# A change to a kernel

A Trainium2 kernel in raw Bass. Each change is traced through the code before it is run; then its result is given, and at the end why.

## The inputs

From the reference program:

~~~python
kernel_name = 'mk_adaln_attn_ffn_d2_seqx_r8_b4e510'
~~~

The reference program's inputs, by name, type and shape:

~~~text
x: float32 [4, 256, 256]
fside_BxSxS_0: float32 [4, 256, 256]
cond_512: float32 [4, 64]
L0_cond_w: float32 [256]
L0_cond_u: float32 [256]
L0_attn_Wq: float32 [256, 256]
L0_attn_bq: float32 [256]
L0_attn_Wk: float32 [256, 256]
L0_attn_bk: float32 [256]
L0_attn_Wv: float32 [256, 256]
L0_attn_bv: float32 [256]
L0_attn_Wo: float32 [256, 256]
L0_attn_bo: float32 [256]
L0_cond2_w: float32 [256]
L0_cond2_u: float32 [256]
L0_ffn_weight: bfloat16 [256, 256]
L1_cond_w: float32 [256]
L1_cond_u: float32 [256]
L1_attn_w_project: float32 [768, 256]
L1_attn_w_out: float32 [256, 256]
L1_cond2_w: float32 [256]
L1_cond2_u: float32 [256]
L1_ffn_wg_router: float32 [32, 256]
L1_ffn_w_gate: float32 [32, 256, 176]
L1_ffn_w_up: float32 [32, 256, 176]
L1_ffn_w_down: float32 [32, 176, 256]
L1_ffn_ws_gate: float32 [256, 352]
L1_ffn_ws_up: float32 [256, 352]
L1_ffn_ws_down: float32 [352, 256]
~~~

## The kernel

This version passes the check below. Parts that the changes do not touch are left out, as marked.

~~~python
from contextlib import ExitStack
import concourse.bass as bass
from concourse import mybir
P = 128
F32 = mybir.dt.float32
F32R = mybir.dt.float32r
BF16 = mybir.dt.bfloat16
I32 = mybir.dt.int32
U32 = mybir.dt.uint32
ACT = mybir.ActivationFunctionType
ALU = mybir.AluOpType
AX = mybir.AxisListType
B, T, C, TD = 4, 256, 256, 64
TOK = B * T
NC = C // P
NT = TOK // P
HEADS, HD = 16, 16
SLOT = 32
HPT = P // SLOT
QUADS = HEADS // HPT
CONDS = 4
HI, LO = 0, 1
PRODUCTS = ((HI, HI), (HI, LO), (LO, HI))
E, TOPK, F, FS = 32, 6, 176, 352
CAP = 2 * (TOK * TOPK // E)
CT = CAP // P
GT = T // P
GROUPS = NT // GT
ROWS = E * CAP
GU = 3 * P
FR = F - P
FH = P // 2
FST = -(-FS // P)
RINGE = 4
LEFT = C
WEIGHTS = C + 1
RW = C + 1 + E
E4M3_MAX = 448.0
V_W, V_U = 0, CONDS * NC
V_BQ, V_BK = 2 * CONDS * NC, 2 * CONDS * NC + NC
V_BO, V_BV = V_BK + NC, V_BK + 2 * NC
V_MASK = V_BV + NC
V_N = V_MASK + 2
def build(nc, A, out):
    ctx = ExitStack()
    with ctx:
        def sb(name, shape, dt=F32):
            return ctx.enter_context(nc.sbuf_tensor(name, shape, dt))
        def ps(name, shape, dt=F32):
            return ctx.enter_context(nc.psum_tensor(name, shape, dt))
        sems = {}
        def sem(name):
            if name not in sems:
                sems[name] = ctx.enter_context(nc.semaphore(name))
            return sems[name]
# ... lines 56 to 94 left out
        S = ps("S", [P, HPT, 512])
        TB = ps("TB", [P, 2, 512])
        PJ = ps("PJ", [P, 512])
        OB = ps("OB", [P, 512])
# ... lines 99 to 132 left out
        sg = sb("sg", [P, 2, 512])
        early = ExitStack()
        def sb_early(name, shape, dt=F32):
            return early.enter_context(nc.sbuf_tensor(name, shape, dt))
# ... lines 137 to 139 left out
        both = sb_early("both", [P, 2, NC, T])
# ... lines 141 to 149 left out
        hidden_f = sb("hidden_f", [P, 2, 2, CAP])
        x_tok = sb("x_tok", [P, NT, RW])
        def over(t, lo, *shape):
            names = "abcd"[:len(t.shape) - 1]
            flat = t[tuple([slice(None)] * len(t.shape))].rearrange(f"p {' '.join(names)} -> p ({' '.join(names)})")
            n = 1
            for d in shape:
                n *= d
            names = "abcd"[:len(shape)]
            return flat[:, lo:lo + n].rearrange(f"p ({' '.join(names)}) -> p {' '.join(names)}",
                                                **dict(zip(names, shape)))
        w8f = over(c_all, 0, NC, C)
        w8m = over(c_all, NC * C, NC, C)
        chosen = over(prob, 0, NT, TOPK, E)
        base = over(side, 0, NT, C)
        xg = over(ratio, 0, RINGE, CT, RW)
        wgu = over(ek, 0, RINGE, NC, GU)
        wd = over(x8m, 0, RINGE, 2, C)
        sil = over(ek, 3072, 2, CAP)
        ye_sb = over(sig, 0, 2, CT, C)
        xe_rows = nc.dram_tensor("xe_rows", [ROWS, RW], F32).ap()
        odd_out = nc.dram_tensor("odd_out", [TOK, C], F32).ap()
        block = ctx.enter_context(nc.Block())
        SPL = T // P
        HALVES = ((0, slice(0, P)), (1, slice(P, 3 * P)))
        def ratio_of(L, b, u):
            r = 2 * b + u // 2
            if L and r == 2 * B - 1:
                return None
            i, bb = (0, r + 1) if r < B - 1 else (1, r - B + 1) if r < 2 * B - 1 else (2, 0)
            n = 1 + r + 2 * B * L
            return i + 2 * L, bb, n, n % 2
        Q_MIN, DEN_SCALE = 2.0 ** -33, 2.0 ** -24
        SCORING, PLACING = 13, 6
        def settle(eng, who):
            eng.sem_inc(sem(f"settled_{who}"), 1)
        def fast(ap):
            return ap.bitcast(F32R)
        def tok(b):
            return bass.ds(b * T, T)
        def flat(ap):
            return ap.rearrange("p c t -> p (c t)")
        def ratio_at(i, b):
            return ratio[:, i // 2, :, tok(b)] if i % 2 else ratio[:, 1, :, tok(B - 1)]
        def by_batch(t):
            return t[:, :, T:].rearrange("p c (b t) -> p b c t", t=T)
        def ek_of(kv, b):
            return ek[:, kv, bass.ds(b, 1), :, :].rearrange("p b c t -> p (b c t)")
        @block.sync
        def _(eng):
# ... lines 200 to 211 left out
            for n, t in (("w_router", w_router), ("ws_gu", ws_gu), ("ws_d", ws_d), ("tri", tri_b), ("ones", ones_b),
                         ("expert_of", expert_of), ("left", left)):
                eng.dma_start(t[tuple([slice(None)] * len(t.shape))], A[n]).then_inc(sem("moe_in"), 16)
            eng.wait_ge(sem("zeros_made"), 1)
            n = 4
# ... lines 217 to 222 left out
            def load_weights(e, j, first):
                if not first:
                    eng.wait_ge(sem("wgu_low"), e - RINGE + 1)
                eng.dma_start(wgu[:, j, :, :], A["wgu"][bass.ds(e, 1)].rearrange("e p k n -> (e p) k n"))\
                   .then_inc(sem(f"wgu_in{j}"), 16)
                if not first:
                    eng.wait_ge(sem("down_mm"), e - RINGE + 1)
                eng.dma_start(wd[:, j, :, :], A["wd"][bass.ds(e, 1)].rearrange("e p k n -> (e p) k n"))\
                   .then_inc(sem(f"wd_in{j}"), 16)
            def load_rows(e, j, first):
                if not first:
                    eng.wait_ge(sem("y_to"), 2 * (e - RINGE + 1))
                    eng.wait_ge(sem("x_turned"), NC * (e - RINGE + 1))
                eng.dma_start(xg[:, j, :, :], xe_rows[bass.ds(e * CAP, CAP), :].rearrange("(t p) c -> p t c", p=P))\
                   .then_inc(sem(f"xg_in{j}"), 16)
            eng.wait_ge(sem("c3_made"), B)
            for j in range(RINGE):
                load_weights(j, j, True)
            eng.wait_ge(sem("scattered"), 16 * NT * TOPK)
            for j in range(RINGE):
                load_rows(j, j, True)
            for t in range(NT):
                eng.wait_ge(sem("base_made"), t + 1)
                eng.dma_start(out[t * P:(t + 1) * P, :], base[:, t, :]).then_inc(sem("base_stored"), 16)
            with eng.Fori(0, E // RINGE - 1, 1) as g:
                for j in range(RINGE):
                    load_rows((g + 1) * RINGE + j, j, False)
                    load_weights((g + 1) * RINGE + j, j, False)
            eng.wait_ge(sem("added_0"), 16 * CT * (E // 2))
            eng.wait_ge(sem("merged"), 16)
        @block.gpsimd
        def _(eng):
# ... lines 255 to 287 left out
            def add(e, j, g):
                eng.wait_ge(sem("y_out"), e + 1)
                if not (isinstance(e, int) and e < 2):
                    eng.wait_ge(sem(f"added_{j % 2}"), 16 * CT * (g * (RINGE // 2) + j // 2))
                settle(eng, "pool")
                for t in range(CT):
                    eng.indirect_dma_start((out, odd_out)[j % 2], bass.IndirectOffsetOnAxis(y_token[:, j, t:t + 1], 0),
                                           ye_sb[:, j % 2, t, :], None, bounds_check=TOK - 1, oob_is_err=False,
                                           compute_op=ALU.add).then_inc(sem(f"added_{j % 2}"), 16)
            eng.wait_ge(sem("base_stored"), 16 * NT)
            def group(g):
                for j in range(RINGE):
                    add(g * RINGE + j, j, g)
# ... lines 301 to 303 left out
            for j in range(2):
                eng.wait_ge(sem(f"added_{j}"), 16 * CT * (E // 2))
            eng.dma_start(out.rearrange("(p r) c -> p (r c)", p=P), odd_out.rearrange("(p r) c -> p (r c)", p=P),
                          max_dma_last_dim=4096, accum_op=ALU.add).then_inc(sem("merged"), 16)
        @block.scalar
        def _(eng):
# ... lines 310 to 320 left out
            def spread_decay(i, b, n, buf):
                if not (isinstance(n, int) and n < 2):
                    eng.wait_ge(sem("backward"), 2 * (n - 1))
                for c in range(NC):
                    ins = eng.activation(decay_t[:, buf, c * T:(c + 1) * T], inner[:, :], ACT.Copy,
                                         scale=decay[:, i * NC + c, bass.ds(b, 1)])
                ins.then_inc(sem("decay_spread"), 1)
            def bonus_exp(i, b, n, buf):
                eng.wait_ge(sem("bonus_arg"), n + 1)
                for c in range(NC):
                    ins = eng.activation(eu[:, buf, 0, c, :], eu[:, buf, 1, c, :], ACT.Exp,
                                         bias=neg_ln_q[:, i * NC + c, bass.ds(b, 1)])
                ins.then_inc(sem("bonus_exp"), 1)
            def inverse(n):
                eng.wait_ge(sem("den_capped"), n + 1)
                eng.activation(rden[:, 1, :, :], rden[:, 0, :, :], ACT.Ln).then_inc(sem("den_ln"), 1)
                eng.wait_ge(sem("den_ln"), n + 1)
                eng.activation(rden[:, 1, :, :], rden[:, 1, :, :], ACT.Exp, scale=-1.0).then_inc(sem("den_inv"), 1)
# ... lines 339 to 350 left out
            def exps(L, v):
                eng.wait_ge(sem(f"turned_score_{L}"), v + 1)
                if v >= 2:
                    eng.wait_ge(sem(f"pv_{L}"), v - 1)
                eng.activation(prob[:, v % 2, :, :], S[:, :, 0:3 * P], ACT.Exp).then_inc(sem(f"exp_{L}"), 1)
            def neg_out(L, v):
                eng.wait_ge(sem(f"neg_mm_{L}"), v + 1)
                if v >= 2:
                    eng.wait_ge(sem(f"turned_score_{L}"), v - 1)
                eng.activation(neg_rows[:, v % 2, :], TB[:, 0, 0:T], ACT.Copy).then_inc(sem(f"neg_out_{L}"), 1)
            def totals_inverse(L, b, c):
                eng.wait_ge(sem(f"pv_{L}"), b * QUADS + 2 * c + 2)
                eng.activation(den_o[:, 0, :], TB[:, 1, 0:T], ACT.Ln).then_inc(sem("total_ln"), 1)
                eng.wait_ge(sem("total_ln"), NC * (B * L + b) + c + 1)
                eng.activation(den_o[:, 0, :], den_o[:, 0, :], ACT.Exp, scale=-1.0).then_inc(sem("total_inv"), 1)
            def o_out(L, b, c):
                eng.wait_ge(sem("o_scaled"), NC * (B * L + b) + c + 1)
                if c == 0 and b:
                    eng.wait_ge(sem(f"y_mm_{L}"), b)
                bias = vec[:, V_BV + c:V_BV + c + 1] if L == 0 else 0.0
                eng.activation(o_sb[:, c, :], o_neg[:, :], ACT.Identity, bias=bias, scale=-1.0)\
                   .then_inc(sem(f"o_out_{L}"), 1)
            def q_out(L, b):
                eng.wait_ge(sem(f"q_mm_{L}"), b + 1)
                eng.wait_ge(sem("bq_masked"), 1)
                if b >= 2:
                    eng.wait_ge(sem(f"turned_score_{L}"), QUADS * (b - 1))
                for c in range(NC):
                    for par in range(2):
                        bias = bq_masked[:, c, par:par + 1] if L == 0 else 0.0
                        ins = eng.activation(q_sb[:, b % 2, 2 * c + par, :], PJ[:, c * T:(c + 1) * T], ACT.Identity,
                                             bias=bias, scale=vec[:, V_MASK + par:V_MASK + par + 1])
                ins.then_inc(sem(f"q_out_{L}"), 1)
            def k_out(L, b):
                eng.wait_ge(sem(f"k_mm_{L}"), b + 1)
                if b >= 2:
                    eng.wait_ge(sem(f"turned_score_{L}"), QUADS * (b - 1))
                for c in range(NC):
                    bias = vec[:, V_BK + c:V_BK + c + 1] if L == 0 else 0.0
                    ins = eng.activation(k_sb[:, b % 2, c, :], PJ[:, c * T:(c + 1) * T], ACT.Identity, bias=bias)
                ins.then_inc(sem(f"k_out_{L}"), 1)
            def v_out(L, b):
                eng.wait_ge(sem(f"v_mm_{L}"), b + 1)
                eng.wait_ge(sem("v_zeroed"), 1)
                if b >= 2:
                    eng.wait_ge(sem(f"pv_{L}"), QUADS * (b - 1))
                for par in range(2):
                    ins = eng.activation(v_sb[:, b % 2, :, par::2, par * HD:(par + 1) * HD],
                                         PJ[:, :].rearrange("p (t h d) -> p t h d", t=SPL, h=HEADS)[:, :, par::2, :],
                                         ACT.Copy)
                ins.then_inc(sem(f"v_out_{L}"), 1)
            def sigmoid_x(L, b):
                eng.wait_ge(sem(f"x_res_{L}"), b + 1)
                eng.activation(sig[:, :, tok(b)], x[:, :, tok(b)], ACT.Sigmoid).then_inc(sem(f"sig_{L}"), 1)
# ... lines 405 to 451 left out
            eng.wait_ge(sem("scale_ab"), 1)
            for b in range(B + 1):
                if b < B:
                    eng.wait_ge(sem("lin8_mm"), b + 1)
                    eng.activation(y8[:, :, tok(b)], S[:, b, :].rearrange("p (c t) -> p c t", c=NC), ACT.Copy,
                                   scale=scale_ab[:, 0:1]).then_inc(sem("y8_made"), 1)
                if b:
                    sigmoid_x(8, b - 1)
            eng.preload_act_table_set("natural_log_exp_and_others")
            attention(1)
            for b in range(B):
                sigmoid_x(1, b)
            for q in range(GROUPS):
                tiles = slice(q * GT, (q + 1) * GT)
                eng.wait_ge(sem("logit_made"), q + 1)
                eng.activation(score[:, tiles, :], logit[:, tiles, :], ACT.Exp).then_inc(sem("score_exp"), 1)
                for t in range(q * GT, (q + 1) * GT):
                    eng.wait_ge(sem("x_tok_mm"), t + 1)
                    eng.activation(x_tok[:, t, 0:C], TB[:, t % 2, 0:C], ACT.Copy).then_inc(sem("x_tok_made"), 1)
            for n in range(TOK // 512 * FST):
                rows = slice(0, min(P, FS - n % FST * P))
                eng.wait_ge(sem("shared_mm"), n + 1)
                if n >= 2:
                    eng.wait_ge(sem("shared_h"), n - 1)
                eng.activation(sg[rows, n % 2, :], S[rows, n % 2 * 2, :], ACT.Silu).then_inc(sem("shared_silu"), 1)
                if n % FST == FST - 1:
                    for t in range(n // FST * 4, n // FST * 4 + 4):
                        eng.wait_ge(sem("base_mm"), t + 1)
                        eng.activation(base[:, t, :], TB[:, t % 2, 0:C], ACT.Copy).then_inc(sem("base_made"), 1)
            def silu(e, j, first):
                eng.wait_ge(sem("gu_mm"), e + 1)
                if not (first and j < 2):
                    eng.wait_ge(sem("h_made"), 2 * (e - 1))
                eng.activation(sil[:, j % 2, :], S[:, 0, 0:CAP], ACT.Silu).then_inc(sem("silu_made"), 1)
                eng.activation(sg[FH:, j % 2, 0:CAP], S[0:FH, 2, 0:CAP], ACT.Silu).then_inc(sem("silu_made"), 1)
            def rows_high(e, j):
                for k in range(NC):
                    eng.wait_ge(sem("x_turned"), NC * e + k + 1)
                    eng.activation(fast(xgT[:, j % 2, HI, k, :]), TB[:, k, 0:CAP], ACT.Copy).then_inc(sem("x_hi"), 1)
            def y_out(e, j, g):
                eng.wait_ge(sem("down_mm"), e + 1)
                eng.wait_ge(sem("y_to"), 2 * e + 2)
                if not (isinstance(e, int) and e < 2):
                    eng.wait_ge(sem(f"added_{j % 2}"), 16 * CT * (g * (RINGE // 2) + j // 2))
                for t in range(CT):
                    src = PJ[:, t * C:(t + 1) * C] if t < 2 else OB[:, 0:C]
                    ins = eng.activation(ye_sb[:, j % 2, t, :], src, ACT.Copy, scale=y_weight[:, j, t:t + 1])
                ins.then_inc(sem("y_out"), 1)
            rows_high(0, 0)
            def group(g, first, last):
                for j in range(RINGE):
                    e = g * RINGE + j
                    if not (last and j == RINGE - 1):
                        rows_high(e + 1, j + 1)
                    silu(e, j, first)
                    if not (first and j == 0):
                        y_out(e - 1, (j - 1) % RINGE, g if j else g - 1)
            group(0, True, False)
            with eng.Fori(1, E // RINGE - 1, 1) as g:
                group(g, False, False)
            group(E // RINGE - 1, False, True)
            y_out(E - 1, RINGE - 1, E // RINGE - 1)
        @block.tensor
        def _(eng):
            def project(b, w, n_out):
                for c in range(NC):
                    for k in range(NC):
                        ins = eng.matmul(PJ[:, c * T:(c + 1) * T], w[:, k, c * P:(c + 1) * P], cst[:, b % 2, k, :],
                                         start=k == 0, stop=k == NC - 1)
                ins.then_inc(sem(n_out), 1)
            def q_mm(L, b):
                if b == 0:
                    eng.wait_ge(sem(f"w{L}_in"), 64)
                    if L:
                        eng.wait_ge(sem("c_ready_1"), 1)
                    else:
                        eng.wait_ge(sem("ratio_made"), 1)
                else:
                    eng.wait_ge(sem("ratio_made"), b + 1 + 2 * B * L)
                    eng.wait_ge(sem(f"v_out_{L}"), b)
                project(b, wq[L], f"q_mm_{L}")
            def k_mm(L, b):
                eng.wait_ge(sem(f"q_out_{L}"), b + 1)
                project(b, wk[L], f"k_mm_{L}")
            def v_mm(L, b):
                eng.wait_ge(sem(f"k_out_{L}"), b + 1)
                if b >= 2:
                    eng.wait_ge(sem(f"x_res_{L}"), b - 1)
                for t in range(SPL):
                    for k in range(NC):
                        ins = eng.matmul(PJ[:, t * C:(t + 1) * C], cst[:, b % 2, k, t * P:(t + 1) * P], wv[L][:, k, :],
                                         start=k == 0, stop=k == NC - 1)
                ins.then_inc(sem(f"v_mm_{L}"), 1)
            def y_mm(L, b):
                eng.wait_ge(sem(f"o_out_{L}"), NC * (b + 1))
                if b == B - 1:
                    eng.wait_ge(sem(f"x_res_{L}"), b)
                else:
                    eng.wait_ge(sem(f"k_out_{L}" if b < B - 2 else f"v_out_{L}"), min(b + 3, B))
                for c in range(NC):
                    for k in range(NC):
                        ins = eng.matmul(PJ[:, c * T:(c + 1) * T], wo[L][:, k, c * P:(c + 1) * P], o_sb[:, k, :],
                                         start=k == 0, stop=k == NC - 1)
                ins.then_inc(sem(f"y_mm_{L}"), 1)
            def scores(L, v):
# ... lines 557 to 561 left out
                for i in range(HPT):
                    eng.matmul(S[:, i, 0:3 * P], ident_b[:, :], causal_b[:, 0, :], start=True, stop=False)
                for st, cols in HALVES:
                    for i in range(HPT):
                        rows = slice(i * SLOT, (i + 1) * SLOT)
                        ins = eng.matmul(S[:, i, cols], q_sb[rows, b % 2, u, st * P:(st + 1) * P],
                                         k_sb[rows, b % 2, u // 2, 0:P * (st + 1)], start=False, stop=st == 1)
                ins.then_inc(sem(f"score_{L}"), 1)
            def turned_scores(L, v):
# ... lines 571 to 573 left out
                for i in range(HPT):
                    eng.matmul(S[:, i, 0:3 * P], ident_b[:, :], causal_b[:, 1, :], start=True, stop=False)
                for kt, (q_cols, cols) in enumerate(((slice(0, T), slice(0, T)), (slice(P, T), slice(T, 3 * P)))):
                    for i in range(HPT):
                        rows = slice(i * SLOT, (i + 1) * SLOT)
                        eng.matmul(S[:, i, cols], k_sb[rows, b % 2, u // 2, kt * P:(kt + 1) * P],
                                   q_sb[rows, b % 2, u, q_cols], start=False, stop=False)
                    for i in range(HPT):
                        rows = slice(i * SLOT, (i + 1) * SLOT)
                        ins = eng.matmul(S[:, i, cols], pick[rows, :], neg_rows[rows, v % 2, q_cols], start=False,
                                         stop=kt == 1)
                ins.then_inc(sem(f"turned_score_{L}"), 1)
            def neg_mm(L, v):
                eng.wait_ge(sem(f"max_{L}"), v + 1)
                if v:
                    eng.wait_ge(sem(f"neg_out_{L}"), v)
                for st in range(T // P):
                    ins = eng.matmul(TB[:, 0, st * P:(st + 1) * P], negmax[:, v % 2, st, :, :].rearrange("p i s -> p (i s)"),
                                     ident[:, :], start=True, stop=True)
                ins.then_inc(sem(f"neg_mm_{L}"), 1)
            def pv(L, v):
# ... lines 595 to 601 left out
                eng.wait_ge(sem(f"exp_{L}"), v + 1)
                for dst, w in ((OB, None), (TB[:, 1, :], ones_p)):
                    for half, q_cols, p_cols in ((0, slice(0, T), slice(0, T)), (1, slice(P, T), slice(T, 3 * P))):
                        for i in range(HPT):
                            head = HEADS // NC * c + 2 * i + par
                            lhs = ones_p[:, par, :] if w is not None else v_sb[:, b % 2, half, head, :]
                            ins = eng.matmul(dst[i * SLOT:(i + 1) * SLOT, q_cols], lhs, prob[:, v % 2, i, p_cols],
                                             start=half == 0 and par == 0, stop=half == 1 and par == 1)
                ins.then_inc(sem(f"pv_{L}"), 1)
# ... lines 611 to 654 left out
            def logits(q):
                eng.wait_ge(sem("c3_made"), q + 1)
                if q:
                    eng.wait_ge(sem("logit_made"), q)
                else:
                    eng.wait_ge(sem("x_res_1"), B)
                for t in range(q * GT, (q + 1) * GT):
                    for k in range(NC):
                        ins = eng.matmul(PJ[:, t * E:(t + 1) * E], c_all[:, k, t * P:(t + 1) * P], w_router[:, k, :],
                                         start=k == 0, stop=k == NC - 1)
                ins.then_inc(sem("logit_mm"), 1)
# ... lines 666 to 671 left out
            def places(q):
                eng.wait_ge(sem("mask_made"), q + 1)
                if q:
                    eng.wait_ge(sem("placing"), PLACING * (q - 1) + 1)
                t, cols = q * GT, slice(q * GT * E, (q + 1) * GT * E)
                eng.matmul(OB[:, cols], tri_b[:, :], mask_b[:, t:t + GT, :].rearrange("p t e -> p (t e)"),
                           start=True, stop=False)
                for before in range(t):
                    eng.matmul(OB[:, cols], ones_b[:, :], mask_b[:, before:before + 1, :].broadcast_to([P, GT, E]),
                               start=False, stop=False)
                for n in range(1, GT):
                    ins = eng.matmul(OB[:, (t + n) * E:(t + GT) * E], ones_b[:, :],
                                     mask_b[:, t + n - 1:t + n, :].broadcast_to([P, GT - n, E]), start=False,
                                     stop=n == GT - 1)
                ins.then_inc(sem("place_mm"), 1)
            def shared_in(n):
                h, f = n // FST, n % FST
                rows = min(P, FS - f * P)
                if n >= 2:
                    eng.wait_ge(sem("shared_h"), n - 1)
                for gu in range(2):
                    for k in range(NC):
                        ins = eng.matmul(S[0:rows, n % 2 * 2 + gu, :], ws_gu[:, k, gu, f * P:f * P + rows],
                                         c_all[:, k, h * 512:(h + 1) * 512], start=k == 0, stop=k == NC - 1)
                ins.then_inc(sem("shared_mm"), 1)
            def shared_out(h):
                for t in range(4 * h, 4 * h + 4):
                    if t >= 2:
                        eng.wait_ge(sem("base_made"), t - 1)
                    else:
                        eng.wait_ge(sem("x_tok_made"), NT)
                    for k in range(NC):
                        eng.matmul(TB[:, t % 2, k * P:(k + 1) * P], x[:, k, t * P:(t + 1) * P], ident[:, :],
                                   start=k == 0, stop=False, skip_group_check=True)
                    eng.wait_ge(sem("shared_h"), FST * (h + 1))
                    for f in range(FST):
                        rows = min(P, FS - f * P)
                        ins = eng.matmul(TB[:, t % 2, 0:C], hs[0:rows, f, (t - 4 * h) * P:(t - 4 * h + 1) * P],
                                         ws_d[0:rows, f, :], start=False, stop=f == FST - 1, skip_group_check=True)
                    ins.then_inc(sem("base_mm"), 1)
            logits(0)
            for q in range(1, GROUPS):
                logits(q)
                places(q - 1)
            shared_in(0)
            places(GROUPS - 1)
            shared_in(1)
            shared_in(2)
            shared_out(0)
            for n in range(FST, 2 * FST):
                shared_in(n)
            shared_out(1)
            def turn_rows(e, j, g, first):
                eng.wait_ge(sem(f"xg_in{j % RINGE}"), 16 * (g + 1))
                for k in range(NC):
                    if first:
                        eng.wait_ge(sem("base_made"), NT)
                    else:
                        eng.wait_ge(sem("x_lo"), NC * (e - 1) + k + 1)
                    for t in range(CT):
                        ins = eng.transpose(TB[:, k, t * P:(t + 1) * P], xg[:, j % RINGE, t, k * P:(k + 1) * P],
                                            ident[:, :])
                    ins.then_inc(sem("x_turned"), 1)
            def gate_up(e, j, first):
                eng.wait_ge(sem("wgu_low"), e + 1)
                eng.wait_ge(sem("x_lo"), NC * (e + 1))
                if not first:
                    eng.wait_ge(sem("h_made"), 2 * e)
                else:
                    eng.wait_ge(sem("shared_h"), 2 * FST)
                for m in range(3):
                    n = 0
                    for k in range(NC):
                        for a, b in PRODUCTS:
                            ins = eng.matmul(S[:, m, 0:CAP], fast(wgu_s[:, j % 2, a, k, m * P:(m + 1) * P]),
                                             fast(xgT[:, j % 2, b, k, :]), start=n == 0, stop=n == NC * len(PRODUCTS) - 1)
                            n += 1
                ins.then_inc(sem("gu_mm"), 1)
            def down(e, j, g, first):
                eng.wait_ge(sem(f"wd_in{j}"), 16 * (g + 1))
                eng.wait_ge(sem("h_made"), 2 * e + 2)
                if not first:
                    eng.wait_ge(sem("y_out"), e)
                for t in range(CT):
                    dst = PJ[:, t * C:(t + 1) * C] if t < 2 else OB[:, 0:C]
                    for part in range(2):
                        ins = eng.matmul(dst, hidden_f[:, j % 2, part, t * P:(t + 1) * P], wd[:, j % RINGE, part, :],
                                         start=part == 0, stop=part == 1)
                ins.then_inc(sem("down_mm"), 1)
            turn_rows(0, 0, 0, True)
            def group(g, first, last):
                for j in range(RINGE):
                    e = g * RINGE + j
                    if not (last and j == RINGE - 1):
                        turn_rows(e + 1, j + 1, g + (j + 1) // RINGE, False)
                    gate_up(e, j, first and j == 0)
                    if not (first and j == 0):
                        down(e - 1, (j - 1) % RINGE, g if j else g - 1, first and j == 1)
            group(0, True, False)
            with eng.Fori(1, E // RINGE - 1, 1) as g:
                group(g, False, False)
            group(E // RINGE - 1, False, True)
            down(E - 1, RINGE - 1, E // RINGE - 1, False)
        @block.vector
        def _(eng):
            eng.wait_ge(sem("cond_in"), 16)
            eng.tensor_reduce(tf[:, :], cond[:, :, :], AX.X, ALU.add).then_inc(sem("tf_sum"), 1)
            eng.wait_ge(sem("side_in"), 16)
            eng.wait_ge(sem("vec_in"), 16)
            eng.tensor_scalar(ek[:, 1, 0, :, :], side[:, :, 0:T], 30.0, None, ALU.min).then_inc(sem("k_capped"), 1)
            eng.wait_ge(sem("tf_made"), 1)
            eng.tensor_scalar(half_tf[:, :], tf[:, :], 0.5, 0.5, ALU.mult, ALU.add).then_inc(sem("tf_parts"), 1)
            eng.tensor_scalar(neg_out_tf[:, :], tf[:, :], -0.2 * DEN_SCALE, -0.8 * DEN_SCALE, ALU.mult, ALU.add).then_inc(sem("tf_parts"), 1)
            eng.wait_ge(sem("dw_made"), 1)
            eng.wait_ge(sem("tf_parts"), 2)
            eng.tensor_tensor(decay[:, :, :], dw[:, :].rearrange("p (n o) -> p n o", o=1).broadcast_to([P, CONDS * NC, B]),
                              half_tf[:, :].rearrange("p (o b) -> p o b", o=1).broadcast_to([P, CONDS * NC, B]), ALU.mult)\
               .then_inc(sem("decay_made"), 1)
            eng.wait_ge(sem("decay_made"), 1)
            eng.tensor_scalar(decay_p[:, :, :], decay[:, :, :], 1.0, None, ALU.add).then_inc(sem("decay_parts"), 1)
            eng.tensor_scalar(decay_m[:, :, :], decay[:, :, :], -1.0, 1.0, ALU.mult, ALU.add).then_inc(sem("decay_parts"), 1)
            eng.wait_ge(sem("decay_parts"), 2)
            eng.tensor_tensor(decay_q[:, :, :], decay_p[:, :, :], decay_m[:, :, :], ALU.mult).then_inc(sem("decay_q"), 1)
            eng.wait_ge(sem("decay_q"), 1)
            eng.tensor_scalar(decay_qg[:, :, :], decay_q[:, :, :], Q_MIN, None, ALU.max).then_inc(sem("decay_qg"), 1)
            eng.wait_ge(sem("decay_qg"), 1)
            eng.reciprocal(inv_q[:, :, :], decay_qg[:, :, :]).then_inc(sem("inv_q"), 1)
            def bonus_arg(i, b, n, buf):
                if not (isinstance(n, int) and n < 2):
                    eng.wait_ge(sem("num_made"), n - 1)
                for c in range(NC):
                    ins = eng.tensor_scalar(eu[:, buf, 1, c, :], side[:, c, tok(b)],
                                            vec[:, V_U + i * NC + c:V_U + i * NC + c + 1], 30.0, ALU.add, ALU.min)
                ins.then_inc(sem("bonus_arg"), 1)
            def scan_forward(i, b, n, buf, kv):
                if kv == 0:
                    eng.wait_ge(sem("decay_spread"), n + 1)
                eng.tensor_tensor_scan(flat(fwd[:, kv, :, :]), decay_t[:, buf, 0:NC * T], ek_of(kv, b), 0.0,
                                       ALU.mult, ALU.add).then_inc(sem("forward"), 1)
                eng.wait_ge(sem("forward"), 2 * n + kv + 1)
                eng.tensor_tensor(fwd[:, kv, :, T - 1:T], fwd[:, kv, :, T - 1:T],
                                  inv_q[:, i * NC:(i + 1) * NC, bass.ds(b, 1)], ALU.mult).then_inc(sem("scaled"), 1)
            def scan_backward(n, buf, kv):
                eng.wait_ge(sem("scaled"), 2 * n + kv + 1)
                if kv and not (isinstance(n, int) and n == 0):
                    eng.wait_ge(sem("num_made"), n)
                eng.tensor_tensor_scan(flat(both[:, kv, :, :])[:, ::-1], decay_t[:, buf, NC * T:0:-1],
                                       flat(fwd[:, kv, :, :])[:, ::-1], 0.0,
                                       ALU.mult, ALU.add).then_inc(sem("backward"), 1)
            def denominator(i, b, n, buf):
                eng.wait_ge(sem("backward"), 2 * n + 1)
                eng.wait_ge(sem("bonus_exp"), n + 1)
                eng.tensor_tensor(nd[:, 0, :, :], both[:, 0, :, :], eu[:, buf, 0, :, :], ALU.add)\
                   .then_inc(sem("den_made"), 1)
                eng.wait_ge(sem("den_made"), n + 1)
                for c in range(NC):
                    ins = eng.tensor_scalar(rden[:, 0, c, :], nd[:, 0, c, :], den_cap[:, i * NC + c, bass.ds(b, 1)],
                                            DEN_SCALE, ALU.max, ALU.mult)
                ins.then_inc(sem("den_capped"), 1)
            def numerator(b, n, buf):
                eng.wait_ge(sem("bonus_exp"), n + 1)
                eng.tensor_tensor(eu[:, buf, 1, :, :], eu[:, buf, 0, :, :], side[:, :, tok(b)], ALU.mult)\
                   .then_inc(sem("bonus_made"), 1)
                eng.wait_ge(sem("bonus_made"), n + 1)
                eng.wait_ge(sem("backward"), 2 * n + 2)
                eng.tensor_tensor(nd[:, 1, :, :], both[:, 1, :, :], eu[:, buf, 1, :, :], ALU.add)\
                   .then_inc(sem("num_made"), 1)
            def refine(n):
                eng.wait_ge(sem("den_inv"), n + 1)
                eng.tensor_tensor(nd[:, 0, :, :], rden[:, 0, :, :], rden[:, 1, :, :], ALU.mult).then_inc(sem("newton"), 1)
                eng.wait_ge(sem("newton"), 2 * n + 1)
                eng.scalar_tensor_tensor(rden[:, 0, :, :], nd[:, 0, :, :], 2.0, rden[:, 1, :, :], ALU.subtract, ALU.mult)\
                   .then_inc(sem("newton"), 1)
            def make_ratio(i, b, n):
                eng.wait_ge(sem("newton"), 2 * n + 2)
                eng.wait_ge(sem("num_made"), n + 1)
                eng.tensor_tensor(ratio_at(i, b), rden[:, 0, :, :], nd[:, 1, :, :], ALU.mult)\
                   .then_inc(sem("ratio_made"), 1)
            def gate(b, n, sigmoid, nsig):
                eng.wait_ge(sem(sigmoid), nsig)
                eng.wait_ge(sem("newton"), 2 * n + 2)
                eng.scalar_tensor_tensor(rden[:, 1, :, :], sig[:, :, tok(b)], neg_out_tf[:, bass.ds(b, 1)],
                                         rden[:, 0, :, :], ALU.mult, ALU.mult).then_inc(sem("gated"), 1)
            def next_input(L, b, n, ngate):
                eng.wait_ge(sem("gated"), ngate)
                eng.wait_ge(sem("num_made"), n + 1)
                if b >= 2:
                    eng.wait_ge(sem(f"v_mm_{L}"), b - 1)
                eng.tensor_tensor(cst[:, b % 2, :, :], rden[:, 1, :, :], nd[:, 1, :, :], ALU.mult)\
                   .then_inc(sem("ratio_made"), 1)
            def apply(dst, i, b, done, sigmoid, nsig, nratio):
                eng.wait_ge(sem(sigmoid), nsig)
                eng.wait_ge(sem("ratio_made"), nratio)
                eng.scalar_tensor_tensor(dst, sig[:, :, tok(b)], neg_out_tf[:, bass.ds(b, 1)],
                                         ratio_at(i, b), ALU.mult, ALU.mult).then_inc(sem(done), 1)
            bonus_arg(0, 0, 0, 0)
# ... lines 868 to 897 left out
            eng.wait_ge(sem("w8_in"), 16)
            eng.tensor_reduce(amax_w[:, :], w8raw[:, :, :], AX.XY, ALU.max, apply_absolute_value=True)\
               .then_inc(sem("amax_w"), 1)
            eng.wait_ge(sem("ek_made"), 2)
            def condition(L, b):
                apply(c_all[:, :, tok(b)], 1 + 2 * L, b, ("c8_made", "c3_made")[L], f"sig_{L}", b + 1, 2 * B * (L + 1))
                if L == 0:
                    eng.wait_ge(sem("c8_made"), b + 1)
                    eng.tensor_reduce(amax_x[:, 0, b:b + 1], c_all[:, :, tok(b)], AX.XY, ALU.max,
                                      apply_absolute_value=True).then_inc(sem("amax_x"), 1)
            def maxima(L, v):
                eng.wait_ge(sem(f"score_{L}"), v + 1)
                eng.wait_ge(sem("negmax_zeroed"), 1)
                if v >= 2:
                    eng.wait_ge(sem(f"neg_mm_{L}"), v - 1)
                for st, cols in HALVES:
                    ins = eng.tensor_reduce(negmax[:, v % 2, st, :, 0], S[:, :, cols], AX.X, ALU.max, negate=True)
                ins.then_inc(sem(f"max_{L}"), 1)
            def scale_o(L, b, c):
                chunk = NC * (B * L + b) + c
                eng.wait_ge(sem("total_inv"), chunk + 1)
                eng.tensor_tensor(den_o[:, 1, :], TB[:, 1, 0:T], den_o[:, 0, :], ALU.mult).then_inc(sem("total_refined"), 1)
                eng.wait_ge(sem("total_refined"), 2 * chunk + 1)
                eng.scalar_tensor_tensor(den_o[:, 1, :], den_o[:, 1, :], 2.0, den_o[:, 0, :], ALU.subtract, ALU.mult)\
                   .then_inc(sem("total_refined"), 1)
                eng.wait_ge(sem("total_refined"), 2 * chunk + 2)
                if chunk:
                    eng.wait_ge(sem(f"o_out_{L}"), NC * b + c) if NC * b + c else eng.wait_ge(sem("o_out_0"), NC * B)
                eng.tensor_tensor(o_neg[:, :], OB[:, 0:T], den_o[:, 1, :], ALU.mult).then_inc(sem("o_scaled"), 1)
            def residual(L, b):
                eng.wait_ge(sem(f"y_mm_{L}"), b + 1)
                for c in range(NC):
                    bias = vec[:, V_BO + c:V_BO + c + 1] if L == 0 else 0.0
                    ins = eng.scalar_tensor_tensor(x[:, c, tok(b)], PJ[:, c * T:(c + 1) * T], bias,
                                                   x[:, c, tok(b)], ALU.add, ALU.add)
                ins.then_inc(sem(f"x_res_{L}"), 1)
            def quantise(dst, v, m, name, count):
                eng.tensor_scalar(m.bitcast(I32), v.bitcast(I32), 0x7F800000, None, ALU.bitwise_and)\
                   .then_inc(sem(name), 1)
                eng.wait_ge(sem(name), count + 1)
                eng.tensor_scalar(m, m, 2.0 ** -6, 1.5 * 2.0 ** 20, ALU.max, ALU.mult).then_inc(sem(name), 1)
                eng.wait_ge(sem(name), count + 2)
                eng.tensor_tensor(v, v, m, ALU.add).then_inc(sem(name), 1)
                eng.wait_ge(sem(name), count + 3)
                eng.tensor_tensor(dst, v, m, ALU.subtract).then_inc(sem(name + "_done"), 1)
            def scale_of(j, gsem):
                eng.wait_ge(sem(gsem), 1)
                eng.tensor_scalar(scale8[:, j:j + 1], gmax[:, j:j + 1], 1.0 / E4M3_MAX, 1e-12, ALU.mult, ALU.max)\
                   .then_inc(sem("scale8"), 1)
                eng.wait_ge(sem("scale8"), 2 - j)
                eng.reciprocal(inv8[:, j:j + 1], scale8[:, j:j + 1]).then_inc(sem("inv8"), 1)
                eng.wait_ge(sem("inv8"), 2 - j)
            def quantise_weight():
                scale_of(1, "gmax_w")
                eng.tensor_scalar(w8f[:, :, :], w8raw[:, :, :], inv8[:, 1:2], None, ALU.mult).then_inc(sem("w8q"), 1)
                eng.wait_ge(sem("w8q"), 1)
                quantise(w8[:, :, :], w8f[:, :, :], w8m[:, :, :], "w8q", 1)
            def attention(L):
# ... lines 956 to 958 left out
                for b in range(B):
                    for u in range(QUADS):
# ... lines 961 to 974 left out
                        if ratio_now:
                            i, bb, n, buf = ratio_now
                            if u % 2 == 0:
                                denominator(i, bb, n, buf)
                            else:
                                scan_forward(i, bb, n, buf, 1)
                                scan_backward(n, buf, 1)
                                numerator(bb, n, buf)
                                refine(n)
                                if i == 2 * L and bb:
                                    gate(bb, n, *(("sig_made", 1), ("sig_8", bb + 1))[L])
                                    next_input(L, bb, n, bb + 1 if L == 0 else B + bb)
                                else:
                                    make_ratio(i, bb, n)
                scale_o(L, B - 1, 1)
# ... lines 990 to 1003 left out
            attention(1)
            lg = PJ[:, 0:NT * E].rearrange("p (t e) -> p t e", t=NT)
            def along(v, n):
                return v.rearrange("p (t o) -> p t o", o=1).broadcast_to([P, GT, n])
            def choose(q):
                tiles, at = range(q * GT, (q + 1) * GT), SCORING * q
                g = slice(q * GT, (q + 1) * GT)
                eng.wait_ge(sem("logit_mm"), q + 1)
                eng.tensor_reduce(logit_max[:, g], lg[:, g, :], AX.X, ALU.max).then_inc(sem("scoring"), 1)
# ... lines 1013 to 1056 left out
            def place_group(q):
                g, at = slice(q * GT, (q + 1) * GT), PLACING * q
                eng.wait_ge(sem("place_mm"), q + 1)
                for t in range(q * GT, (q + 1) * GT):
                    ins = eng.tensor_tensor(chosen[:, t, :, :], chosen[:, t, :, :],
                                            OB[:, t * E:(t + 1) * E].rearrange("p (o e) -> p o e", o=1)
                                            .broadcast_to([P, TOPK, E]), ALU.mult)
                ins.then_inc(sem("placing"), 1)
                eng.wait_ge(sem("placing"), at + 1)
                eng.tensor_reduce(place[:, g, :], chosen[:, g, :, :], AX.X, ALU.add).then_inc(sem("placing"), 1)
                eng.wait_ge(sem("placing"), at + 2)
                eng.tensor_scalar(valid[:, g, :], place[:, g, :], float(CAP), None, ALU.is_lt).then_inc(sem("placing"), 1)
                eng.wait_ge(sem("placing"), at + 3)
                eng.tensor_tensor(slot[:, 0, g, :], place[:, g, :], valid[:, g, :], ALU.mult).then_inc(sem("placing"), 1)
                eng.tensor_scalar(slot[:, 2, g, :], valid[:, g, :], -float(ROWS), float(ROWS), ALU.mult, ALU.add)\
                   .then_inc(sem("placing"), 1)
                eng.wait_ge(sem("placing"), at + 5)
                eng.scalar_tensor_tensor(slot[:, 1, g, :], top_ef[:, g, 0:TOPK], float(CAP), slot[:, 0, g, :],
                                         ALU.mult, ALU.add).then_inc(sem("placing"), 1)
                eng.wait_ge(sem("placing"), at + PLACING)
                eng.tensor_tensor(slot_i[:, g, :], slot[:, 1, g, :], slot[:, 2, g, :], ALU.add)\
                   .then_inc(sem("slots_made"), 1)
            choose(0)
            for q in range(1, GROUPS):
                choose(q)
                place_group(q - 1)
            place_group(GROUPS - 1)
            for n in range(TOK // 512 * FST):
                rows = slice(0, min(P, FS - n % FST * P))
                eng.wait_ge(sem("shared_silu"), n + 1)
                if n >= FST:
                    eng.wait_ge(sem("base_mm"), 4)
                eng.tensor_tensor(hs[rows, n % FST, :], sg[rows, n % 2, :], S[rows, n % 2 * 2 + 1, :], ALU.mult)\
                   .then_inc(sem("shared_h"), 1)
            def weights_split(e, j, g):
                eng.wait_ge(sem(f"wgu_in{j}"), 16 * (g + 1))
                if not (isinstance(e, int) and e < 2):
                    eng.wait_ge(sem("gu_mm"), e - 1)
                eng.tensor_copy(fast(wgu_s[:, j % 2, HI, :, :]), wgu[:, j, :, :]).then_inc(sem("w_hi"), 1)
                eng.wait_ge(sem("w_hi"), e + 1)
                eng.tensor_tensor(fast(wgu_s[:, j % 2, LO, :, :]), wgu[:, j, :, :], wgu_s[:, j % 2, HI, :, :],
                                  ALU.subtract).then_inc(sem("wgu_low"), 1)
            def send_to(e, j, g):
                eng.wait_ge(sem(f"xg_in{j}"), 16 * (g + 1))
                if not (isinstance(e, int) and e < RINGE):
                    eng.wait_ge(sem(f"added_{j % 2}"), 16 * CT * ((g - 1) * (RINGE // 2) + j // 2 + 1))
                eng.tensor_scalar(y_token[:, j, :], xg[:, j, :, LEFT], -1.0, float(TOK), ALU.mult, ALU.add)\
                   .then_inc(sem("y_to"), 1)
                eng.tensor_copy(y_weight[:, j, :].rearrange("p (t o) -> p t o", o=1), xg[:, j, :, bass.ds(e + WEIGHTS, 1)])\
                   .then_inc(sem("y_to"), 1)
            def rows_low(e, j):
                for k in range(NC):
                    eng.wait_ge(sem("x_hi"), NC * e + k + 1)
                    eng.tensor_tensor(fast(xgT[:, j % 2, LO, k, :]), TB[:, k, 0:CAP], xgT[:, j % 2, HI, k, :], ALU.subtract)\
                       .then_inc(sem("x_lo"), 1)
            def hidden(e, j):
                if not (isinstance(e, int) and e < 2):
                    eng.wait_ge(sem("down_mm"), e - 1)
                eng.wait_ge(sem("silu_made"), 2 * e + 1)
                eng.tensor_tensor(hidden_f[:, j % 2, 0, :], sil[:, j % 2, :], S[:, 1, 0:CAP], ALU.mult)\
                   .then_inc(sem("h_made"), 1)
                eng.wait_ge(sem("silu_made"), 2 * e + 2)
                eng.tensor_tensor(hidden_f[FH:, j % 2, 1, :], sg[FH:, j % 2, 0:CAP], S[FH:, 2, 0:CAP],
                                  ALU.mult).then_inc(sem("h_made"), 1)
            for j in range(2):
                eng.memset(hidden_f[0:FH, j, 1, :], 0.0).then_inc(sem("h_padded"), 1)
            eng.wait_ge(sem("h_padded"), 2)
            weights_split(0, 0, 0)
            weights_split(1, 1, 0)
            send_to(0, 0, 0)
            rows_low(0, 0)
            def group(g, first, last):
                for j in range(RINGE):
                    e = g * RINGE + j
                    final = last and j == RINGE - 1
                    if not final:
                        rows_low(e + 1, j + 1)
                    hidden(e, j)
                    if not (last and j >= RINGE - 2):
                        weights_split(e + 2, (j + 2) % RINGE, g + (j + 2) // RINGE)
                    if not final:
                        send_to(e + 1, (j + 1) % RINGE, g + (j + 1) // RINGE)
            group(0, True, False)
            with eng.Fori(1, E // RINGE - 1, 1) as g:
                group(g, False, False)
            group(E // RINGE - 1, False, True)
def layout(inputs):
    import numpy as np
    def chunks(w, n=NC):
        return np.ascontiguousarray(w.reshape(n, P, -1).transpose(1, 0, 2))
    f32 = {k: np.asarray(v) for k, v in inputs.items()}
    bf16 = f32["L0_ffn_weight"].dtype
    a = {"x": chunks(f32["x"].reshape(TOK, C).T), "side": chunks(f32["fside_BxSxS_0"].reshape(TOK, C).T),
         "cond": f32["cond_512"]}
    vec = np.zeros((P, V_N), np.float32)
    for i, n in enumerate(("L0_cond", "L0_cond2", "L1_cond", "L1_cond2")):
        vec[:, V_W + i * NC:V_W + (i + 1) * NC] = f32[n + "_w"].reshape(NC, P).T
        vec[:, V_U + i * NC:V_U + (i + 1) * NC] = f32[n + "_u"].reshape(NC, P).T
    for at, n in ((V_BQ, "L0_attn_bq"), (V_BK, "L0_attn_bk"), (V_BO, "L0_attn_bo"), (V_BV, "L0_attn_bv")):
        vec[:, at:at + NC] = f32[n].reshape(NC, P).T
    for par in range(2):
        vec[(np.arange(P) // HD) % 2 == par, V_MASK + par] = HD ** -0.5
    a["vec"] = vec
    a["ident"] = np.eye(P, dtype=np.float32)
    a["ident_b"] = np.eye(P).astype(bf16)
    causal = np.where(np.arange(P)[None, :] > np.arange(P)[:, None], -1e30, 0.0)
    a["causal"] = np.stack([np.concatenate([m, np.zeros((P, P)), m], 1) for m in (causal, causal.T)], 1).astype(bf16)
    proj = f32["L1_attn_w_project"]
    for l, (q, k, v, o) in enumerate(((f32["L0_attn_Wq"], f32["L0_attn_Wk"], f32["L0_attn_Wv"], f32["L0_attn_Wo"]),
                                      (proj[:C], proj[C:2 * C], proj[2 * C:], f32["L1_attn_w_out"]))):
        a[f"wq{l}"], a[f"wk{l}"], a[f"wv{l}"] = chunks(q.T), chunks(k.T), chunks(v.T)
        a[f"wo{l}"] = chunks(o.T)
# ... lines 1169 to 1178 left out
    a["wgu"] = np.ascontiguousarray(wgu.reshape(E, NC, P, GU).transpose(0, 2, 1, 3))
    wd = np.zeros((E, P, 2, C), np.float32)
    wd[:, :, 0] = f32["L1_ffn_w_down"][:, :P]
    wd[:, :FR, 1] = wd[:, FH:FH + FR, 1] = f32["L1_ffn_w_down"][:, P:]
    a["wd"] = wd
    a["tri"] = (np.arange(P)[:, None] < np.arange(P)[None, :]).astype(bf16)
    a["ones"] = np.ones((P, P), bf16)
    a["left"] = (TOK - np.arange(NT)[None, :] * P - np.arange(P)[:, None]).astype(np.float32)
    a["expert_of"] = np.tile(np.arange(E, dtype=np.float32), (P, 1))
    return a
def kernel(**inputs):
    import numpy as np
    import concourse.bacc as bacc
    from concourse.bass_utils import run_bass_kernel_spmd
    nc = bacc.Bacc("TRN2", target_bir_lowering=False, num_devices=1)
    arrays = {f"in_{n}": v for n, v in layout(inputs).items()}
    args = {n[3:]: nc.dram_tensor(n, v.shape, mybir.dt.from_np(v.dtype), kind="ExternalInput").ap()
            for n, v in arrays.items()}
    out = nc.dram_tensor("out_0", (TOK, C), F32, kind="ExternalOutput").ap()
    build(nc, args, out)
    r = run_bass_kernel_spmd(nc, [arrays], core_ids=[0])
    return np.asarray(r.results[0]["out_0"]).reshape(B, T, C)
~~~

## The check

Each version is built for the chip and then run in the instruction-level simulator with its race detector on. The run must end, and the outputs must be finite and agree with the reference within bounds. A version can fail by a data race, a semaphore race, a deadlock, NaN or inf, wrong values, a read of memory that it has not written, or a refusal by the build. The simulator fills memory that was never written with NaN and refuses most reads of bytes that still belong to an earlier tile.

## Change 1, to the kernel above

~~~diff
--- before.py
+++ after.py
@@ -494,7 +494,7 @@
                 if not (isinstance(e, int) and e < 2):
                     eng.wait_ge(sem(f"added_{j % 2}"), 16 * CT * (g * (RINGE // 2) + j // 2))
                 for t in range(CT):
-                    src = PJ[:, t * C:(t + 1) * C] if t < 2 else OB[:, 0:C]
+                    src = (PJ, OB, PJ)[t][:, t // 2 * C:(t // 2 + 1) * C]
                     ins = eng.activation(ye_sb[:, j % 2, t, :], src, ACT.Copy, scale=y_weight[:, j, t:t + 1])
                 ins.then_inc(sem("y_out"), 1)
             rows_high(0, 0)
@@ -752,11 +752,12 @@
                 eng.wait_ge(sem("h_made"), 2 * e + 2)
                 if not first:
                     eng.wait_ge(sem("y_out"), e)
-                for t in range(CT):
-                    dst = PJ[:, t * C:(t + 1) * C] if t < 2 else OB[:, 0:C]
-                    for part in range(2):
-                        ins = eng.matmul(dst, hidden_f[:, j % 2, part, t * P:(t + 1) * P], wd[:, j % RINGE, part, :],
-                                         start=part == 0, stop=part == 1)
+                for part in range(2):
+                    for t in range(CT):
+                        rows = slice(0, P) if part == 0 else (slice(0, FH), slice(FH, P), slice(FH, P))[t]
+                        ins = eng.matmul((PJ, OB, PJ)[t][:, t // 2 * C:(t // 2 + 1) * C],
+                                         hidden_f[rows, j % 2, part, t * P:(t + 1) * P], wd[rows, j % RINGE, part, :],
+                                         start=part == 0 and t < 2, stop=part == 1, skip_group_check=True)
                 ins.then_inc(sem("down_mm"), 1)
             turn_rows(0, 0, 0, True)
             def group(g, first, last):
@@ -1116,11 +1117,9 @@
                 eng.tensor_tensor(hidden_f[:, j % 2, 0, :], sil[:, j % 2, :], S[:, 1, 0:CAP], ALU.mult)\
                    .then_inc(sem("h_made"), 1)
                 eng.wait_ge(sem("silu_made"), 2 * e + 2)
-                eng.tensor_tensor(hidden_f[FH:, j % 2, 1, :], sg[FH:, j % 2, 0:CAP], S[FH:, 2, 0:CAP],
-                                  ALU.mult).then_inc(sem("h_made"), 1)
-            for j in range(2):
-                eng.memset(hidden_f[0:FH, j, 1, :], 0.0).then_inc(sem("h_padded"), 1)
-            eng.wait_ge(sem("h_padded"), 2)
+                eng.tensor_tensor(hidden_f[0:FH, j % 2, 1, 0:P], sg[FH:, j % 2, 0:P], S[FH:, 2, 0:P], ALU.mult)
+                eng.tensor_tensor(hidden_f[FH:, j % 2, 1, P:], sg[FH:, j % 2, P:CAP], S[FH:, 2, P:CAP], ALU.mult)\
+                   .then_inc(sem("h_made"), 1)
             weights_split(0, 0, 0)
             weights_split(1, 1, 0)
             send_to(0, 0, 0)
~~~

### Trace

1. Hunks in order.
- `y_out` (scalar): the source for t = 0, 1, 2 changes from PJ low, PJ high, OB to `(PJ, OB, PJ)[t][:, t // 2 * C:...]`.
- `down` (tensor): the loops become part-major. The destinations change in the same way. Part 1 uses 64 contraction rows (0:64 for t=0, 64:128 for t=1 and 2). `start` is true only for part 0 with t < 2, and `skip_group_check=True` is added.
- `hidden` (vector): the single product into `hidden_f[FH:, j % 2, 1, :]` becomes two. Columns 0:128 go to partitions 0:64, columns 128:384 to partitions 64:128. Only the second increments `h_made`.
- The two memsets of `hidden_f[0:FH, j, 1, :]`, the semaphore `h_padded` and its wait go.

2. Constants. CAP = 2·(1024·6/32) = 384, CT = 3, C = 256, F = 176, FR = 48, FH = 64. PJ and OB are each 512 fp32, one bank. For t=0 the slice is PJ[:, 0:256], for t=1 it is OB[:, 0:256] (1//2 = 0), and for t=2 it is PJ[:, 256:512]. The producer and `y_out` use the same expression, so block t of the result reaches `ye_sb[:, j % 2, t, :]` with `y_weight[:, j, t:t + 1]`. Every slice lies inside one bank.

3. Do the accumulation bits survive the new order? Part 0, t=0 has `start` and 128 output partitions. It clears PJ's bits over the bank in all four quadrants, writes columns 0:256 and sets their bits. t=1 does the same in OB. t=2 has start false and writes PJ columns 256:512. Those bits were cleared by t=0 and nothing has set them since, so it overwrites. No later `start` falls in PJ within this call, so part 1 adds on all three blocks. The Trainium skill's PSUM page gives exactly this idiom: `first_mm` only on the first matmul issued in the bank, later groups on disjoint columns. Had t=2 kept its own start, it would have cleared the bits of t=0's partial sum between the parts; `start=part == 0 and t < 2` prevents that.

4. Next trip. For e = 1 the first matmul has start true again in PJ, so stale bits on columns 256:512 from e = 0 are cleared before t=2. The same holds in a middle trip (e = 14) and for the final `down(E - 1, ...)`. The group check is skipped on every matmul of the call, as `shared_out` already does for its open bank group.

5. Does part 1 read only written bytes? t=0 reads `hidden_f[0:64, j % 2, 1, 0:128]`, written by the first new product. t=1 reads rows 64:128, columns 128:256, and t=2 reads the same rows, columns 256:384. Both are covered by the second product's `P:`. What stays unwritten is rows 0:64, columns 128:384 and rows 64:128, columns 0:128; no matmul names them. The lost memset therefore leaves no NaN behind.

6. Are the values right? `layout` prints `wd[:, :FR, 1] = wd[:, FH:FH + FR, 1] = ...[:, P:]`, so weight rows 0:48 hold the same remainder as rows 64:112, over a zero array. The first product takes `sg[64+r]` times `S[64+r, 2]` and puts it in row r. Row r of `wd` is then the matching one. Rows 48:64 meet zero weights, and their hidden values come from the same padding rows that rows 112:128 used before. The lines that pad `wgu` are left out, but the same S rows were already multiplied by zero weight rows in the earlier form.

7. Operand rules for the first product. The inputs are `sg` (SBUF, start 64) and `S` (PSUM, start 64), with output start 0 in SBUF. There is one PSUM tensor input and one SBUF input, so the two-SBUF-input quadrant hazard does not arise. Can the output start in another quadrant than the inputs? The VectorE page tracks the input and output start quadrants separately, and treats a change as a hold on starting, not as illegal. Lane counts are 64 on all three, at starts 0 and 64.

8. Semaphore counts. `h_made` gains one from the part 0 product and one from the last part 1 product: still 2 per expert. For e = 0 it ends at 2, meeting `2 * e + 2`; for e = 31 it ends at 64. The uncounted middle product sits between two counted ones on the vector queue. ScalarE and VectorE queues are strict FIFO, so the final increment covers the middle write. `k_out`, `residual` and `maxima` signal a run of instructions in this way too. `gate_up` waits for `2 * e`, so S bank 2 is not rewritten under the middle read; `silu` waits for `2 * (e - 1)`, covering `sg`.

9. Reuse of `hidden_f`. For e ≥ 2, `down_mm >= e - 1` precedes all three writes; at e = 2 it is 1, so `down(0)` is complete. The removed `h_padded` had only its own wait of 2 on the same engine. The first writes to rows 0:64 of part 1 now come later than the memsets did, after `silu_made`, so any storage shared with early tensors is entered later, not sooner.

10. PJ and OB against scalar reads. `down(e)` waits for `y_out >= e` before its first matmul, so the reads of both banks for e−1 are complete. The first `down` waits for `h_made` 2, and vector gets there after `choose` and `place_group`, the last readers of PJ and OB. `y_out` waits for `down_mm`, carried by part 1, t=2, the last matmul issued. Matmuls complete in program order even across row tiles, so all six are covered.

11. Row tiles: can two TensorE writes collide in PJ? The skill warns that different row tiles may not access one bank at once. Part 1, t=0 uses rows 0:64 into PJ. t=1 uses rows 64:128 into OB, a different bank, so overlapping with t=0 is harmless. t=2 uses rows 64:128 into PJ. It shares its row tile with t=1, so it must stream after t=1, which did not start before t=0 and has the same 256 columns. The interposed OB matmul thus separates the two PJ writers. Only a tail overlap during the array's drain is conceivable. Part 0, t=2 uses all rows, so part 1, t=0 cannot run beside it. Except before the final `down(E - 1, ...)`, whose part 0 uses all rows, the next matmuls after t=2 go to TB or S.

12. Matmul operands. In part 1 both the stationary and moving slices use the same `rows`, with K = 64 starting at 0 or 64, legal row tile positions. The output still spans 128 partitions from 0, and the operands stay fp32.

13. Weighing. Bits, bytes, counts and bank mapping all close. The riskiest new access is part 1, t=2 into PJ from the lower row tile shortly after t=0 from the upper one. It is closed by the order `(PJ, OB, PJ)` together with `(slice(0, FH), slice(FH, P), slice(FH, P))[t]`, leaving a small residue for how strictly row tile overlap is judged. The unstarted write to PJ's upper half is closed by t=0's start. The forecast is that the version passes.

Verdict before the run: it passes the check (chance of passing: 85 in 100).

### Result

The version failed with a data race.

~~~text
PsumBankConflict: PSUM bank conflict (core 0): PE WRITE(PJ) and the earlier PE WRITE(PJ) both use PSUM bank 6, partitions 0-31, and nothing orders them: the earlier instruction is PE instruction #1918 and engine PE is only synchronized with PE instructions through #1890. PSUM collision: two Tensor Engine matmuls from different row tiles (stationary operands at SBUF partitions 0 and 64, tiling mode 64x128) write the same PSUM bank quadrant (partitions 0-127 and 0-127) without ordering. The PE array runs different row tiles of one tiling mode concurrently; on trn2 this is NRT error 1004 (PSUM_COLLISION) at 4 or more fp32 columns per matmul and silently wrong sums at 1-2 columns.
Prior Instruction I-3719 :  PE Matmult out=[dt.float32@PJ_set:[[512, 128], [1, 256]]] in=[dt.float32@x8m_set+256:[[2048, 64], [1, 256]], dt.float32@hidden_f_set+384:[[1536, 64], [1, 128]]] start_tensor_calc=False stop_tensor_calc=True tile_size=(64, 128) tile_position=(0, 0) 
Current Instruction I-3721 :  PE Matmult out=[dt.float32@PJ_set+256:[[512, 128], [1, 256]]] in=[dt.float32@x8m_set+131328:[[2048, 64], [1, 256]], dt.float32@hidden_f_set+98944:[[1536, 64], [1, 128]]] start_tensor_calc=False stop_tensor_calc=True tile_size=(64, 128) tile_position=(64, 0)  update:S[down_mm]++1
~~~

## Why change 1 failed

Another version passed the same check. Against the failing version:

~~~diff
--- before.py
+++ after.py
@@ -754,7 +754,7 @@
                     eng.wait_ge(sem("y_out"), e)
                 for part in range(2):
                     for t in range(CT):
-                        rows = slice(0, P) if part == 0 else (slice(0, FH), slice(FH, P), slice(FH, P))[t]
+                        rows = slice(0, P) if part == 0 else (slice(0, FH), slice(FH, P), slice(0, FH))[t]
                         ins = eng.matmul((PJ, OB, PJ)[t][:, t // 2 * C:(t // 2 + 1) * C],
                                          hidden_f[rows, j % 2, part, t * P:(t + 1) * P], wd[rows, j % RINGE, part, :],
                                          start=part == 0 and t < 2, stop=part == 1, skip_group_check=True)
@@ -1110,6 +1110,8 @@
                     eng.wait_ge(sem("x_hi"), NC * e + k + 1)
                     eng.tensor_tensor(fast(xgT[:, j % 2, LO, k, :]), TB[:, k, 0:CAP], xgT[:, j % 2, HI, k, :], ALU.subtract)\
                        .then_inc(sem("x_lo"), 1)
+            def by_tile(ap):
+                return ap.rearrange("p (t n) -> p t n", n=P)
             def hidden(e, j):
                 if not (isinstance(e, int) and e < 2):
                     eng.wait_ge(sem("down_mm"), e - 1)
@@ -1117,8 +1119,9 @@
                 eng.tensor_tensor(hidden_f[:, j % 2, 0, :], sil[:, j % 2, :], S[:, 1, 0:CAP], ALU.mult)\
                    .then_inc(sem("h_made"), 1)
                 eng.wait_ge(sem("silu_made"), 2 * e + 2)
-                eng.tensor_tensor(hidden_f[0:FH, j % 2, 1, 0:P], sg[FH:, j % 2, 0:P], S[FH:, 2, 0:P], ALU.mult)
-                eng.tensor_tensor(hidden_f[FH:, j % 2, 1, P:], sg[FH:, j % 2, P:CAP], S[FH:, 2, P:CAP], ALU.mult)\
+                eng.tensor_tensor(by_tile(hidden_f[0:FH, j % 2, 1, :])[:, 0::2, :], by_tile(sg[FH:, j % 2, 0:CAP])[:, 0::2, :],
+                                  by_tile(S[FH:, 2, 0:CAP])[:, 0::2, :], ALU.mult)
+                eng.tensor_tensor(hidden_f[FH:, j % 2, 1, P:2 * P], sg[FH:, j % 2, P:2 * P], S[FH:, 2, P:2 * P], ALU.mult)\
                    .then_inc(sem("h_made"), 1)
             weights_split(0, 0, 0)
             weights_split(1, 1, 0)
~~~

In `down`, part 1 takes its contraction rows from `(slice(0, FH), slice(FH, P), slice(FH, P))[t]`, and its banks from `(PJ, OB, PJ)[t]`. So t=0 writes PJ from row tile (0, 0) and t=2 writes PJ from row tile (64, 0).

The ids match. I-3719 reads `hidden_f_set+384` (j slot 0, part 1, t=0). I-3721 reads +98944 = 64·1536 + 384 + 256 (t=2). `x8m_set+131328` is 64·2048 + 256.

No wait stands among the six matmuls: PE is synchronized only through #1890, while the earlier write is #1918. The rule is in the message and on the PSUM page: different row tiles of one tiling mode writing one bank quadrant need ordering that queue order does not give. Disjoint columns do not help.

The repair's `slice(0, FH)` for t=2 puts both PJ writers in one row tile, leaving tile 64 only to OB. `by_tile(...)[:, 0::2, :]` moves token tiles 0 and 2 of the hidden remainder to rows 0:64 to match. That cures it.

On a chip the page measures error 1004 for such pairs at 4 or more columns. Here a 256-column OB matmul of tile 64 stands between. Not run; harm is unclear.

The trace in hindsight. Step 11 found the exact pair and closed it wrongly. It said "The interposed OB matmul thus separates the two PJ writers" and dismissed "a tail overlap during the array's drain". That is a timing estimate from equal column counts, not an ordering. The step itself recalled that different row tiles may not access one bank at once, and the PSUM page says that software must ensure synchronization. The printed loop has no wait between t=0 and t=2, so the pair was unordered. Step 13 then reduced this to "a small residue".

Step 8 reached a sound end. The passing version keeps the uncounted first product with the same start partitions. Steps 3 to 6, on accumulation bits, written rows and weights, stand against the code.

To carry over. When matmuls are cut to partial contraction rows, list row tile and PSUM bank for each one; two different row tiles of one tiling mode on one bank quadrant need a real synchronization between them, and neither queue order nor an interposed matmul to another bank counts as one for the checker.
